# A change to a kernel

A Trainium2 kernel in raw Bass. Each change is traced through the code before it is run; then its result is given, and at the end why.

## The inputs

From the reference program:

~~~python
kernel_name = 'mk_adj_preln_d2_adj_r2_0a3ae3'
_drawn_inputs = setup_inputs
def setup_inputs(seed: int=0):
    np.random.seed(seed)
    _w = jnp.asarray
    def _rec_inputs():
        import jax
        import jax.numpy as jnp
        _gk = jax.random.key(seed)
        x = -9.806e-05 + 1 * jax.random.normal(jax.random.fold_in(_gk, 1), (4096, 64), jnp.float32)
        _a = jax.random.bernoulli(jax.random.fold_in(_gk, 2), 0.000976562, (4096, 4096))
        _a = jnp.logical_or(_a, jnp.swapaxes(_a, -1, -2))
        _a = jnp.logical_or(_a, jnp.eye(4096, dtype=bool))
        adj = _a.astype(jnp.int32)
        return (x, adj)
    x, adj = _rec_inputs()
    def _L0_gnn_setup():
        import jax, jax.numpy as jnp
        import numpy as np
        ALPHA = 0.2
        NEG_BIG = -9000000000000000.0
        key = jax.random.key(seed)
        k1, k2, k3, k4, k5 = jax.random.split(key, 5)
        N, M, F_in, F_out = (4096, 4096, 64, 64)
        item_embs = jax.random.normal(k1, (N, F_in), dtype=jnp.float32)
        entity_embs = jax.random.normal(k2, (M, F_in), dtype=jnp.float32)
        adj = jax.random.randint(k3, (N, M), 0, 2, dtype=jnp.int32)
        W = jax.random.normal(k4, (F_in, F_out), dtype=jnp.float32)
        a = jax.random.normal(k5, (2 * F_out, 1), dtype=jnp.float32)
        return {'item_embs': item_embs, 'entity_embs': entity_embs, 'adj': adj, 'W': W, 'a': a}
    _L0_gnn_all = _L0_gnn_setup()
    _L0_gnn_in = {k: v for k, v in _L0_gnn_all.items() if k in ('entity_embs', 'W', 'a')}
    del _L0_gnn_all
    def _L1_gnn_setup():
        import jax, jax.numpy as jnp
        import numpy as np
        N = 8192
        D = 64
        key = jax.random.key(seed)
        kx, ka = jax.random.split(key)
        x = jax.random.normal(kx, (N, D), dtype=jnp.float32)
        adj = jax.random.randint(ka, (N, N), 0, 2, dtype=jnp.int32)
        return {'x': x, 'adj': adj}
    _L1_gnn_all = _L1_gnn_setup()
    _L1_gnn_in = {k: v for k, v in _L1_gnn_all.items() if k in ()}
    del _L1_gnn_all
    return {'x': x, 'adj': adj, 'L0_gnn_entity_embs': _L0_gnn_in['entity_embs'], 'L0_gnn_W': _L0_gnn_in['W'], 'L0_gnn_a': _L0_gnn_in['a']}
def setup_inputs(seed=0):
    import zlib
    import numpy as np
    out = dict(_drawn_inputs(seed))
    spreads = {}
    factors = {}
    for name, (base, spread) in spreads.items():
        noise = np.random.default_rng([zlib.crc32(name.encode()), seed]).standard_normal(out[name].shape)
        drawn = base * np.exp(spread * noise) if base else spread * noise
        out[name] = jnp.asarray(drawn.astype(out[name].dtype))
    for name, factor in factors.items():
        out[name] = (out[name] * factor).astype(out[name].dtype)
    return out
~~~

## The kernel

This version passes the check below. Parts that the changes do not touch are left out, as marked.

~~~python
from contextlib import ExitStack
import concourse.bass as bass
from concourse import mybir
P = 128
F32 = mybir.dt.float32
BF16 = mybir.dt.bfloat16
FP8 = mybir.dt.float8e4
I32 = mybir.dt.int32
U16 = mybir.dt.uint16
U8 = mybir.dt.uint8
I8 = mybir.dt.int8
ALU = mybir.AluOpType
ACT = mybir.ActivationFunctionType
X = mybir.AxisListType.X
ALPHA = 0.2
EPS = 1e-5
HALF = 512
SUB = HALF // P
HALVES = (1, 1, 2, 2, 2)
CHUNK = 2048
UNIT = 2 * CHUNK
SLOTS = 27
YS = 7
FOUR_FROM = 128
KC = 32
STEPS = 18
SHIFT = 13
BASE = 6
ROUND = 1.5 * 2.0 ** 23
FLOOR = 16.0
EDGE = 56
CODE = 256 - EDGE - 48
SPAN = 46.0
NONE = 128.0
STEP = 8.0
ORDER = ((1, 0), (1, 1), (0, 0), (0, 1), (2, 0), (2, 1), (2, 2), (2, 3), (3, 0), (3, 1), (3, 2), (3, 3),
# ... lines 37 to 39 left out
PIECE_AT = (50, 52, 64, 67, 72, 78, 83, 84, 89, 93, 97, 100, 104, 107, 112, 116, 120)
PIECES = len(PIECE_AT)
VISITS = (1, 3, 7)
OPENS = (0, 2, 4, 8, 12, 16, 22)
PART_AT = (77, 91, 123)
UNDER_WAY = 11
def graph_layers(nc, adj_t, xt, ent, w_t, a_cols, eye, out, N, M, D):
    NB = len(HALVES)
    NH = N // HALF
    NP = NH // 2
    NT = M // P
    IT = N // P
    NQ = NT // 4
    first = [sum(HALVES[:b]) for b in range(NB + 1)]
    chunk0 = [f * NQ for f in first]
    NC = chunk0[NB]
    NC_STEPS = [NT * m // 2 for m in HALVES]
    start_of = [sum(NC_STEPS[:b]) for b in range(NB + 1)]
    STEPS_ALL = start_of[NB]
    def width(b):
        return HALVES[b] * HALF
    def block_at(n):
        b = max(b for b in range(NB) if start_of[b] <= n)
        return b, n - start_of[b]
    def single(b):
        return HALVES[b] == 1
    def pair(b):
        return first[b] // 2
    def cols(b):
        return slice(first[b] % 2 * HALF, first[b] % 2 * HALF + width(b))
    def tiles(b):
        return 4 // HALVES[b]
    def block_of(q):
        return max(b for b in range(NB) if chunk0[b] <= q)
    def step_of(p):
        b = block_of(p)
        return start_of[b] + (p - chunk0[b]) * 2
    def step_past(p):
        return step_of(p) + 2
    def unit_at(b, u):
        return chunk0[b] // 2 + u
    def steps_of(U):
        b = block_of(2 * U)
        return start_of[b] + (2 * U - chunk0[b]) * 2
    def chunks_of(p, j):
        if p == 0:
            return chunk0[0] + j, chunk0[1] + j
        return chunk0[p + 1] + 2 * j, chunk0[p + 1] + 2 * j + 1
    NU = NC // 2
    def last_piece(U):
        return max(v for v, (p, j) in enumerate(ORDER) if 2 * U in chunks_of(p, j) or 2 * U + 1 in chunks_of(p, j))
    def free_at(U):
        v = last_piece(U)
        return max(steps_of(U), PIECE_AT[v] + SUB if v < PIECES else STEPS_ALL)
    free_first = sorted(range(SLOTS), key=free_at)
    slot_of = list(range(SLOTS)) + free_first[:NU - SLOTS]
    def chunk_at(q):
        return slot_of[q // 2], q % 2 * CHUNK
    def landed_of(q):
        return slot_of[q // 2] * 2 + q % 2, 16 * (1 + (q // 2 >= SLOTS))
    SUMS = [None, (0, 0, 0, 1, 2, 3, 5, 6), (7, 9, 12, 14, 15, 18, 22, 23), (30, 30, 32, 38, 39, 43, 41, 52),
            (58, 62, 67, 68, 76, 78, 80, 85)]
    READ = [None] + [s[-1] + 4 for s in SUMS[1:]]
    TURN = [None] + [s[-1] + 2 for s in SUMS[1:]]
    LARGEST = [None] + [t + 3 for t in TURN[1:]]
    VROWS = [None] + [t + 2 for t in TURN[1:]]
    VOUT = [None] + [t + 2 for t in VROWS[1:]]
    SROWS = [None, 0, 20, 14]
    FIN = [dict(den=2, comb=2, back=3, inv=5, bc=5, t=7, e=7, c=9, xc=8, sq=9, var=9, vs=10, hi=13, r=15, mid=15, lo=18)] + [
           dict(den=2, comb=None, back=None, inv=5, bc=4, t=8, e=7, c=8, xc=8, sq=8, var=9, vs=10, hi=12, r=14, mid=14, lo=14)] * (NP - 2)
    LONE, LONE_AT = 3, 13
    NORM = {2: dict(sq=0, var=1, vs=1, dev=4, h=8), 3: dict(sq=2, var=2, vs=3, dev=6, h=10)}
    COLS_AT = (12, 19, 24)
    SUM_IN = [STEPS_ALL - YS, STEPS_ALL - YS + 1]
    ctx = ExitStack()
    with ctx:
        def sb(name, shape, dt):
            return ctx.enter_context(nc.sbuf_tensor(name, shape, dt))
        def ps(name, shape, dt=F32):
            return ctx.enter_context(nc.psum_tensor(name, shape, dt))
        def sem(name):
            return ctx.enter_context(nc.semaphore(name))
# ... lines 122 to 127 left out
        xs = sb("xs", [P, NP, HALF], F32)
        h0 = sb("h0", [P, NP, HALF], F32)
# ... lines 130 to 140 left out
        w8 = sb("w8", [P, P], F32)
# ... lines 142 to 146 left out
        a_sb = sb("a_sb", [D, 2], F32)
# ... lines 148 to 168 left out
        both = mats[:, 4, 0:D]
# ... lines 170 to 176 left out
        wt_sb = num[0:D, 0:2 * D]
# ... lines 178 to 184 left out
        def masks(v, i, s):
            p, j = ORDER[v]
            if p == 0:
                slot, at = chunk_at(chunk0[s] + j)
                at += i * HALF
            else:
                slot, at = chunk_at(chunks_of(p, j)[i // 2])
                at += i % 2 * 2 * HALF + s * HALF
            return am[:, slot, at:at + HALF]
        def diagonal(v):
            p, j = ORDER[v]
            slot, at = chunk_at(chunk0[j % 2] + j) if p == 0 else chunk_at(chunks_of(p, j)[0])
            step = HALF + P if p == 0 else 2 * HALF + P
            at += slot * UNIT + (j % 2 * HALF if p else 0)
            return am_flat[:, at:at + SUB * step].rearrange("p (i k) -> p i k", k=step)[:, :, 0:P]
        def part(k):
            return h0[:, (0, 1, 0)[k]]
        pa = ps("pa", [P, 4, HALF])
        pb = ps("pb", [P, 4, HALF])
        turned = pa[:, 2]
        rowp = pa[:, 3]
        def acc2(b):
            return pb[:, (2, 1)[b % 2]]
        dens = pb[:, 0]
        def gather(v):
            p = ORDER[v][0]
            return pb[:, 3] if v <= VISITS[-1] else (pa[:, 0], pa[:, 1], pb[:, 1], pb[:, 3])[p]
        def bank_s(i):
            return (rowp, turned)[i]
        def bank_t(i):
            return (turned, rowp)[i]
        def bank_n(p):
            return pb[:, (2, 0, 1, 3)[p]]
        esums = pb[:, 3, 0:4 * (D + 1)]
        def bank_c(p):
            return pa[:, 1] if p == 0 else pb[:, 3]
        ld_w = sem("ld_w")
        ld_eye = sem("ld_eye")
        ld_ent = sem("ld_ent")
        ld_x = sem("ld_x")
        ld_late = sem("ld_late")
# ... lines 226 to 235 left out
        w8_ready = sem("w8_ready")
# ... lines 237 to 240 left out
        gtab_ready = sem("gtab_ready")
        tb_ready = sem("tb_ready")
        esum_ps = sem("esum_ps")
        esum_sb = sem("esum_sb")
# ... lines 245 to 249 left out
        var0_sb = sem("var0_sb")
        sd_ready = sem("sd_ready")
        rstd0_ps = sem("rstd0_ps")
        h0_ready = sem("h0_ready")
        s8c_ps = sem("s8c_ps")
        s_col = sem("s_col")
        srow_ps = sem("srow_ps")
        s8_ready = sem("s8_ready")
# ... lines 258 to 260 left out
        um_ready = sem("um_ready")
        vb_ready = sem("vb_ready")
        vrow_ps = sem("vrow_ps")
        vx_ready = sem("vx_ready")
# ... lines 265 to 301 left out
        def unit_of(j):
            return j // 2 + 1
        def natural(p):
            at = slice(p * 2 * SUB, (p + 1) * 2 * SUB)
            return rs.rearrange("p (t d) -> p t d", d=D), at
        OWN = [v for v, (p, j) in enumerate(ORDER) if j // 2 == p]
        def own_at(v):
            return PIECE_AT[v] - 3
        block = ctx.enter_context(nc.Block())
        @block.sync
        def _(sp):
            sp.dma_start(wt_sb, w_t).then_inc(ld_w, 16)
            sp.dma_start(a_sb[:], a_cols).then_inc(ld_w, 16)
            sp.dma_start(enta[:], ent).then_inc(ld_ent, 16)
            sp.dma_start(mats[:], eye).then_inc(ld_eye, 16)
            sp.dma_start(xs[:, 0:2], xt[:, 0:2]).then_inc(ld_x, 16)
            sp.wait_ge(landed[landed_of(chunk0[1] - 1)[0]], landed_of(chunk0[1] - 1)[1])
            sp.dma_start(xs[:, 2:NP], xt[:, 2:NP]).then_inc(ld_late, 16)
            for p in range(NP):
                sp.wait_ge(out_ready, p + 1)
                sp.dma_start(out[p], yp[:, p, 0:HALF]).then_inc(out_done, 16)
            sp.wait_ge(out_done, 16 * NP)
        @block.gpsimd
        def _(pool):
            g = nc.gpsimd
            steps = [0]
            def link(ins):
                steps[0] += 1
                ins.then_inc(pool_chain, 1)
                pool.wait_ge(pool_chain, steps[0])
            def load(q):
                if q // 2 == SLOTS - 2:
                    pool.wait_ge(m2_ready, 1)
                if q >= UNDER_WAY:
                    k, n = landed_of(q - UNDER_WAY)
                    pool.wait_ge(landed[k], n)
                if q // 2 >= SLOTS:
                    U = slot_of[q // 2]
                    pool.wait_ge(coded_ready, U + 1)
                    pool.wait_ge(piece_done, last_piece(U) + 1)
                slot, at = chunk_at(q)
                pool.dma_start(am[:, slot, at:at + CHUNK], adj_t[q]).then_inc(landed[landed_of(q)[0]], 16)
            load(0)
            g.iota(krow, [[1, KC]], base=0, channel_multiplier=0,
                   allow_small_or_imprecise_dtypes=True).then_inc(consts, 1)
            for k in range(P // KC):
                link(g.iota(wk[k * KC:(k + 1) * KC], [[0, 1]], base=1, channel_multiplier=1,
# ... lines 349 to 356 left out
            pool.wait_ge(w1_sb, 1)
            g.tensor_tensor(w8[:], onesf[:], w1c[:].to_broadcast([P, P]), ALU.mult).then_inc(w8_ready, 1)
            pool.wait_ge(wn_sb, 1)
            link(g.tensor_tensor(wn[:], wn[:], half[:], ALU.pow))
            g.tensor_scalar(wn[:], wn[:], 1.001 * D ** 0.5, 0.0, ALU.mult, ALU.add).then_inc(wn_ready, 1)
            pool.wait_ge(ld_eye, 16)
            link(g.tensor_tensor(w8s[:], w1c[:].to_broadcast([P, 2]), mean2, ALU.mult))
            g.tensor_scalar(w8s[:], w8s[:], float(D), 0.0, ALU.mult, ALU.add).then_inc(w8_ready, 1)
            def deviations_first(p):
                pool.wait_ge(var0_sb, p + 1)
                link(g.tensor_scalar(rstd0[:, p], rstd0[:, p], 1.0, EPS, ALU.mult, ALU.add))
                g.tensor_tensor(rstd0[:, p], rstd0[:, p], mhalf[:], ALU.pow).then_inc(sd_ready, 1)
            for q in range(4, UNDER_WAY):
                load(q)
            deviations_first(0)
            deviations_first(1)
            for q in range(UNDER_WAY, 24):
                load(q)
            deviations_first(2)
            deviations_first(3)
            pool.wait_ge(esum_sb, 1)
            def third(k, dst):
                return g.tensor_tensor(dst, esp[:, 0], eyef[:, k:k + 1].to_broadcast([P, D + 1]), ALU.mult)
            w = 2 * (D + 1)
            link(g.tensor_tensor(ta[:, 0:w], ta[:, 0:w], ta[:, w:2 * w], ALU.add))
            link(g.tensor_tensor(esum[:, 0], ta[:, 0:D + 1], ta[:, D + 1:w], ALU.add))
# ... lines 383 to 386 left out
            link(g.tensor_tensor(esum[:, 0], esum[:, 0], esp[:, 0], ALU.subtract))
            link(third(1, esum[:, 1]))
            link(g.tensor_tensor(esp[:, 1], esp[:, 1], esum[:, 1], ALU.add))
            link(g.tensor_copy(esp[:, 0], esum[:, 0]))
            link(third(2, esum[:, 1]))
            g.tensor_tensor(esp[:, 1], esp[:, 1], esum[:, 1], ALU.add).then_inc(esp_ready, 1)
            def deviations(b):
                pool.wait_ge(var_sb, b + 1)
                link(g.tensor_scalar(rstd[:], rstd[:], 1.0, EPS, ALU.mult, ALU.add))
                g.tensor_tensor(rstd[:], rstd[:], mhalf[:], ALU.pow).then_inc(rstd_ready, 1)
            def own(w):
                p, j = ORDER[w]
                pool.wait_ge(eyeb_ready, 1)
                pool.wait_ge(coded_ready, chunks_of(p, j)[j % 2 if p == 0 else 0] // 2 + 1)
                e = diagonal(w)
                g.tensor_tensor(e, e, eyeb[:].unsqueeze(1).to_broadcast([P, SUB, P]), ALU.add,
                                saturate=False).then_inc(own_ready, 1)
            def load_step(q):
                if q // 2 < SLOTS:
                    return max(0, int((q - 24) * 1.4))
                return free_at(slot_of[q // 2])
# ... lines 408 to 421 left out
            deviations(NP - 1)
            for w in OWN[6:]:
                own(w)
        @block.scalar
        def _(act):
            sc = nc.scalar
            act.wait_ge(wrow_ps, 1)
            sc.copy(wrow, turned[:, 0:D]).then_inc(wrow_sb, 1)
            sc.activation(w1c[:], turned[:, D:D + 1], ACT.Copy, scale=1 - ALPHA).then_inc(w1_sb, 1)
            act.wait_ge(wn_ps, 1)
            sc.copy(wn[:], turned[:, D:D + 1]).then_inc(wn_sb, 1)
            act.wait_ge(ld_eye, 16)
            sc.copy(eyeb[:], eyef).then_inc(eyeb_ready, 1)
            def s_rows(p):
                if p == 0:
                    act.wait_ge(tb_ready, 1)
                if p >= 2:
                    act.wait_ge(y_made, start_of[p])
                for i in range(2):
                    act.wait_ge(srow_ps, 2 * p + i + 1)
                    sc.activation(s8b[:, p % 2, i * HALF:(i + 1) * HALF], bank_s(i), ACT.Copy,
                                  scale=delta[:, 1:2]).then_inc(s8_ready, 1)
            def v_rows(b, h):
                i = h - first[b]
                act.wait_ge(vrow_ps, h + 1)
                if b >= 3 and i == 0:
                    act.wait_ge(coded_ready, chunk0[b - 1] // 2)
                    act.wait_ge(lone_ready, b - 1)
                at = h % 2 * HALF
                sc.copy(vx[:, pair(b) % 2, at:at + HALF], bank_s(i)).then_inc(vx_ready, 1)
            def sums_out(b):
                act.wait_ge(pv_done, start_of[b + 1])
# ... lines 454 to 466 left out
            def combined():
                act.wait_ge(comb_ps, 1)
                sc.copy(inv, turned[D:P]).then_inc(inv_in, 1)
                act.wait_ge(comb_ps, 2)
                sc.copy(num[:], pb[:, 3]).then_inc(comb_sb, 1)
            def negatives(b):
                act.wait_ge(a_ready, b + 1)
                sc.activation(tm[:], ta[:], ACT.Relu, scale=-1.0).then_inc(neg_ready, 1)
                act.wait_ge(neg_ready, b + 1)
                sc.activation(tm[:], tm[:], ACT.Exp, scale=-1.0).then_inc(expm_ready, 1)
            def squares(b):
                act.wait_ge(xc_ps, b + 1)
                sc.activation(tm[:], turned, ACT.Square).then_inc(sq_ready, 1)
                sc.activation(ta[:], turned, ACT.Relu).then_inc(relu_ready, 1)
            def variances(b):
                act.wait_ge(var_ps, b + 1)
                if b >= 1:
                    act.wait_ge(hh_ready, b)
                sc.copy(rstd[:], rowp[:, 0:2 * SUB]).then_inc(var_sb, 1)
            def normed_again(b):
                act.wait_ge(hn_ps, b + 1)
                act.wait_ge(rstd_ready, b + 1)
                hh, at = natural(b)
                for c in range(SUB):
                    for s in range(2):
                        k = c * 2 + s
                        e = sc.activation(hh[:, s * SUB + c], turned[:, k * D:(k + 1) * D], ACT.Copy,
                                          scale=rstd[:, k:k + 1])
                e.then_inc(hh_ready, 1)
            def highs(b):
                hh, at = natural(b)
                act.wait_ge(hh_ready, b + 1)
                sc.copy(h3[:, at, 0:D], hh).then_inc(hi_ready, 1)
            def middles(b):
                hh, at = natural(b)
                act.wait_ge(rest_ready, b + 1)
                sc.copy(h3[:, at, D:2 * D], hh).then_inc(mid_ready, 1)
            def move_out(k):
                act.wait_ge(piece_done, VISITS[k] + 1)
                act.wait_ge(a_ready, (1, 2, 2)[k])
                if k == 2:
                    act.wait_ge(part_added, 1)
                sc.copy(part(k), pb[:, 3]).then_inc(part_ready, 1)
            def squares_first(p):
                act.wait_ge(x0_ps, p + 1)
                sc.activation(sq0[:, p], bank_n(p), ACT.Square).then_inc(x0_sq, 1)
                sc.activation(h0[:, p], bank_n(p), ACT.Relu).then_inc(x0_relu, 1)
            def variances_first(p):
                act.wait_ge(var0_ps, p + 1)
                sc.copy(rstd0[:, p].rearrange("p (s c) -> p c s", s=2),
                        rowp[:, p * 2 * SUB:(p + 1) * 2 * SUB].rearrange("p (c s) -> p c s", s=2)
                        ).then_inc(var0_sb, 1)
            def s_cols(pairs):
                at = slice(pairs.start * 2 * SUB, pairs.stop * 2 * SUB)
                act.wait_ge(s8c_ps, pairs.stop)
                sc.copy(s8c[:, at].rearrange("p (u s c) -> p u c s", s=2, c=SUB),
                        bank_c(pairs.start)[:, at].rearrange("p (u c s) -> p u c s", c=SUB, s=2)).then_inc(s_col, 1)
            for p in range(2):
                squares_first(p)
                variances_first(p)
            s_rows(0)
            s_cols(range(0, 1))
            v_rows(0, 0)
            act.wait_ge(esum_ps, 1)
            sc.copy(ta[:, 0:4 * (D + 1)], esums).then_inc(esum_sb, 1)
            for n in range(STEPS_ALL):
                b, jt = block_at(n)
                act.wait_ge(y_made, n + 1)
                m = 2 // HALVES[b]
                for r in range(m):
# ... lines 537 to 578 left out
        def _(dve):
            v = nc.vector
            steps = [0]
            def link(ins):
                steps[0] += 1
                ins.then_inc(dve_chain, 1)
                dve.wait_ge(dve_chain, steps[0])
            def normed(p):
                dve.wait_ge(rstd0_ps, p + 1)
                dve.wait_ge(x0_relu, p + 1)
                v.tensor_tensor(h0[:, p], h0[:, p], bank_n(p), ALU.mult).then_inc(h0_ready, 1)
            dve.wait_ge(ld_w, 32)
            v.tensor_copy(arep, a_sb[:, 1:2].to_broadcast([D, P])).then_inc(arep_ready, 1)
            dve.wait_ge(wrow_sb, 1)
            dve.wait_ge(ld_ent, 16)
# ... lines 594 to 618 left out
            v.tensor_tensor(gtab[:], gtab[:], pw[:].bitcast(F32).unsqueeze(2).to_broadcast([P, NT, KC]),
                            ALU.mult).then_inc(gtab_ready, 1)
            link(v.tensor_scalar(lim[:, 5:6], lim[:, 2:3], 1.0 / ((KC - 1.0) * STEPS), None, ALU.mult))
            link(v.tensor_scalar(lim[:, 6:7], lim[:, 5:6], -1.5 * STEPS + 0.5 - BASE / SHIFT + 0.05, None, ALU.mult))
# ... lines 623 to 637 left out
            def read_sums(b):
                W = width(b)
                k = first[b] % 2
                sums = pa[:, k:k + HALVES[b]].rearrange("p k i -> p (k i)").bitcast(I32)
                dve.wait_ge(g_done, (b + 1) * NQ)
                if b >= 1:
                    dve.wait_ge(gt_ps, first[b])
                link(v.tensor_scalar(gmax[:, 0:W], sums, wk[:], None, ALU.min))
                v.scalar_tensor_tensor(out=gmax[:, 0:W], in0=sums, scalar=2.0 ** -23 / SHIFT, in1=gmax[:, 0:W],
                                       op0=ALU.mult, op1=ALU.add).then_inc(gmax_ready, 1)
            def largest(b, h):
                i = h - first[b]
                dve.wait_ge(gt_ps, h + 1)
                v.tensor_reduce(um[:, i * SUB:(i + 1) * SUB], bank_t(i).rearrange("p (c k) -> p c k", k=P),
                                X, ALU.max).then_inc(um_ready, 1)
            def shifts(b):
                s = HALVES[b] * SUB
                dve.wait_ge(um_ready, first[b + 1])
                dve.wait_ge(s_col, 1 if pair(b) == 0 else 2)
                link(v.tensor_scalar(vq[:, 0, 0:s], um[:, 0:s], lim[:, 5:6], lim[:, 7:8], ALU.mult, ALU.add))
                link(v.tensor_tensor(vq[:, 1, 0:s], vq[:, 0, 0:s], s8c[:, first[b] * SUB:first[b + 1] * SUB], ALU.add))
                link(v.scalar_tensor_tensor(out=vq[:, 2, 0:s], in0=vq[:, 0, 0:s], scalar=ALPHA, in1=vq[:, 1, 0:s],
                                            op0=ALU.mult, op1=ALU.max))
                link(v.tensor_scalar(vq[:, 1, 0:s], vq[:, 2, 0:s], lim[:, 8:9], lim[:, 11:12], ALU.mult, ALU.add))
                link(v.scalar_tensor_tensor(out=vq[:, 0, 0:s], in0=um[:, 0:s], scalar=STEPS / 2.0, in1=vq[:, 1, 0:s],
                                            op0=ALU.is_ge, op1=ALU.mult))
                if b >= 1:
                    dve.wait_ge(vrow_ps, first[b])
                v.tensor_scalar(vb[:, 0:s], vq[:, 0, 0:s], NONE, None, ALU.add).then_inc(vb_ready, 1)
            def codes(b, U, lo, hi):
                t = 2 * tiles(b)
                return v.tensor_tensor(coded[:].bitcast(U16).rearrange("p (t i) -> p t i", t=t)[:, lo:hi],
                                       am[:, slot_of[U]].bitcast(U16).rearrange("p (t i) -> p t i", t=t)[:, lo:hi],
                                       vx[:, pair(b) % 2, cols(b)].bitcast(U16).unsqueeze(1).to_broadcast(
                                           [P, hi - lo, width(b) // 2]), ALU.add)
            def put_codes(b, u):
                U = unit_at(b, u)
                if u == 0:
                    dve.wait_ge(vx_ready, first[b + 1])
                dve.wait_ge(y_made, steps_of(U))
                codes(b, U, 0, 2 * tiles(b)).then_inc(coded_ready, 1)
            def first_codes(k):
                if k == 0:
                    dve.wait_ge(vx_ready, 1)
                    link(codes(0, 0, 0, tiles(0)))
                else:
                    codes(0, 0, tiles(0), 2 * tiles(0)).then_inc(coded_ready, 1)
            def lone_rows(b):
                dve.wait_ge(vx_ready, first[b + 1])
                if b >= 2:
                    dve.wait_ge(pv_done, start_of[b - 1] + LONE_AT + 2)
                v.tensor_scalar(lone[:, cols(b)], vx[0:3, pair(b) % 2, cols(b)], NONE, None,
                                ALU.is_equal).then_inc(lone_ready, 1)
            def inverses(b):
                if b == 0:
                    dve.wait_ge(inv_in, 1)
                else:
                    dve.wait_ge(den_sb, 2 * (b + 2))
                    link(v.tensor_tensor(inv, inv, rs[D:P], ALU.add))
                link(v.transpose(turn32, inv))
                link(v.reciprocal(cols32, cols32))
                v.transpose(inv, turn32).then_inc(inv_sb, 1)
            def weighted(b):
                dve.wait_ge(inv_ps, b + 1)
                if b == 0:
                    dve.wait_ge(comb_sb, 1)
                else:
                    dve.wait_ge(num_sb, 2 * (b + 2))
                    dve.wait_ge(hn_ps, b)
                link(v.tensor_tensor(ta[:], num[:], turned, ALU.mult))
                v.tensor_tensor(ta[:], ta[:], h0[:, b], ALU.add).then_inc(a_ready, 1)
            def rows_on(b):
                dve.wait_ge(expm_ready, b + 1)
                link(v.scalar_tensor_tensor(out=ta[:], in0=ta[:], scalar=0.0, in1=tm[:], op0=ALU.max, op1=ALU.add))
                v.tensor_tensor(xs[:, b], ta[:], xs[:, b], ALU.add).then_inc(c_ready, 1)
            def rows_normed():
                dve.wait_ge(hn_ps, NP)
# ... lines 715 to 731 left out
            def rests(b):
                hh, at = natural(b)
                dve.wait_ge(hi_ready, b + 1)
                v.tensor_tensor(hh, hh, h3[:, at, 0:D], ALU.subtract).then_inc(rest_ready, 1)
            def lasts(b):
                hh, at = natural(b)
                dve.wait_ge(mid_ready, b + 1)
                v.tensor_tensor(h3[:, at, 2 * D:3 * D], hh, h3[:, at, D:2 * D], ALU.subtract).then_inc(h_ready, 1)
            def add_part(k):
                p = ORDER[VISITS[k]][0]
                dve.wait_ge(part_ready, k + 1)
                dve.wait_ge(xc_ps, unit_of(2 * p + 1))
                v.tensor_tensor(xs[:, p], xs[:, p], part(k), ALU.add).then_inc(part_added, 1)
            normed(0)
            dve.wait_ge(eyeb_ready, 1)
            read_sums(0)
            normed(1)
            largest(0, 0)
            shifts(0)
            first_codes(0)
            for n in range(STEPS_ALL):
                b, jt = block_at(n)
                W = width(b)
                c = jt // 2
                if jt == 0:
                    dve.wait_ge(s8_ready, 2 * (pair(b) + 1))
                if n == 2 or n and jt % SUB == 0:
                    dve.wait_ge(coded_ready, unit_at(b, c // 2) + 1)
                if n >= YS:
                    dve.wait_ge(pv_done, n - YS + 1)
                m = 2 // HALVES[b]
                for r in range(m):
# ... lines 764 to 803 left out
            for r in range(2):
                n = STEPS_ALL - 4 + 2 * r
                dve.wait_ge(exp_done, n + 2)
                dve.wait_ge(pv_done, SUM_IN[r] + (2 if SUM_IN[r] % 2 == 0 else 1))
                v.tensor_tensor(yp[:, SUM_IN[r] % YS], yp[:, n % YS], yp[:, (n + 1) % YS], ALU.add).then_inc(y_summed, 1)
            inverses(NP - 1)
# ... lines 810 to 819 left out
        def _(pe):
            t = nc.tensor
            pe.wait_ge(arep_ready, 1)
            t.matmul(turned[:, 0:D], arep, wt_sb[:, 0:D], start=True, stop=True)
            t.matmul(turned[:, D:D + 1], wt_sb, a_sb[:, 0:1], start=True, stop=True).then_inc(wrow_ps, 1)
            pe.wait_ge(w8_ready, 1)
            t.matmul(turned[:, D:D + 1], w8[0:D], w1c[0:D], start=True, stop=True).then_inc(wn_ps, 1)
            def variance(p):
                pe.wait_ge(x0_sq, p + 1)
                if p >= 1:
                    pe.wait_ge(var0_sb, p)
                if p >= 2:
                    pe.wait_ge(vx_ready, 1)
                for c in range(SUB):
                    at = (p * SUB + c) * 2
                    mm = t.matmul(rowp[:, at:at + 2], sq0[:, p, c * P:(c + 1) * P], mean2, start=True, stop=True)
                mm.then_inc(var0_ps, 1)
            def deviation(p):
                pe.wait_ge(sd_ready, p + 1)
                pe.wait_ge(x0_relu, p + 1)
                for c in range(SUB):
                    for s in range(2):
                        k = s * SUB + c
                        mm = t.matmul(bank_n(p)[s * D:(s + 1) * D, c * P:(c + 1) * P],
                                      rstd0[:, p, k:k + 1].to_broadcast([P, D]), eyef,
                                      start=True, stop=True, tile_position=(0, s * D))
                mm.then_inc(rstd0_ps, 1)
            def s_rows(p):
                pe.wait_ge(h0_ready, p + 1)
                pe.wait_ge(w8_ready, 2)
                if p == 0:
                    pe.wait_ge(var0_sb, 2)
                    pe.wait_ge(gtab_ready, 1)
                else:
                    pe.wait_ge(vx_ready, 2 * p)
                    pe.wait_ge(s8_ready, 2 * p)
                if p >= 2:
                    pe.wait_ge(var_sb, p - 1)
                    pe.wait_ge(hh_ready, p - 1)
                for i in range(2):
                    s = i * D
                    t.matmul(bank_s(i), w8[s:s + D], h0[s:s + D, p], start=True, stop=True).then_inc(srow_ps, 1)
            def s_cols(p):
                pe.wait_ge(h0_ready, 1 if p == 0 else NP)
                for c in range(SUB):
                    at = (p * SUB + c) * 2
                    mm = t.matmul(bank_c(p)[:, at:at + 2], h0[:, p, c * P:(c + 1) * P], w8s[:], start=True, stop=True)
                mm.then_inc(s8c_ps, 1)
            def biggest(b, k):
                m, T, W = HALVES[b], tiles(b), width(b)
                for q in range(chunk0[b] + k * m, chunk0[b] + (k + 1) * m):
                    pe.wait_ge(landed[landed_of(q)[0]], landed_of(q)[1])
                if b == 1 and k == 0:
                    pe.wait_ge(s_col, 1)
                if b >= 2 and k == 0:
                    pe.wait_ge(gmax_ready, b)
                for i in range(m):
                    for g in range(4):
                        jt = 4 * k + g
                        slot, at = chunk_at(chunk0[b] + jt // T)
                        at += jt % T * W + i * HALF
                        mm = t.matmul(pa[g * KC:(g + 1) * KC, first[b] % 2 + i], gtab[:, jt],
                                      am[:, slot, at:at + HALF],
                                      start=(k == 0), stop=(k == NQ - 1), tile_position=(0, g * KC))
                mm.then_inc(g_done, 1)
            def turn(b, h):
                i = h - first[b]
                pe.wait_ge(gmax_ready, b + 1)
                pe.wait_ge(s8_ready, 2 * (pair(b) + 1))
                if b >= 1:
                    pe.wait_ge(um_ready, first[b])
                for c in range(SUB):
                    mm = t.transpose(bank_t(i)[:, c * P:(c + 1) * P],
                                     gmax[:, i * HALF + c * P:i * HALF + (c + 1) * P], eyef)
                mm.then_inc(gt_ps, 1)
            def v_rows(b, h):
                i = h - first[b]
                pe.wait_ge(vb_ready, b + 1)
                pe.wait_ge(eyeb_ready, 1)
                pe.wait_ge(um_ready, first[b + 1])
                if b == 1:
                    pe.wait_ge(vx_ready, 1)
                    pe.wait_ge(var0_sb, NP)
                for c in range(SUB):
                    k = i * SUB + c
                    mm = t.matmul(bank_s(i)[:, c * P:(c + 1) * P], vb[:, k:k + 1].to_broadcast([P, P]), eyeb[:],
                                  start=True, stop=True)
                mm.then_inc(vrow_ps, 1)
            def lone_rows(b):
                pe.wait_ge(esp_ready, 1)
                pe.wait_ge(lone_ready, b + 1)
                r = lone[:, cols(b)].rearrange("p (s i) -> p s i", i=HALF)
                for i in range(HALVES[b]):
                    for d in range(0, D, 32):
                        t.matmul(acc2(b)[i * D + d:i * D + d + 32, :], esp[0:3, 1, d:d + 32], r[:, i],
                                 start=False, stop=False, tile_position=(0, i * D + d))
                for i in range(HALVES[b]):
                    t.matmul(dens[i * 32:i * 32 + 1, :], esp[0:3, 1, D:D + 1], r[:, i], start=False, stop=False,
                             tile_position=(0, i * 32))
            def combined():
                pe.wait_ge(den_sb, 4)
                pe.wait_ge(vx_ready, first[3])
                for s in range(2):
                    at = D + 32 * s
# ... lines 924 to 931 left out
            def spread(b):
                pe.wait_ge(inv_sb, b + 1)
                if b + 1 < NP:
                    pe.wait_ge(vx_ready, 2 * (b + 2))
                else:
                    pe.wait_ge(hh_ready, b)
                t.matmul(turned, pick[D:P], inv, start=True, stop=True).then_inc(inv_ps, 1)
            def centred(b):
                pe.wait_ge(c_ready, b + 1)
                t.matmul(turned, centre, xs[:, b], start=True, stop=True).then_inc(xc_ps, 1)
            def variance_again(b):
                pe.wait_ge(sq_ready, b + 1)
                pe.wait_ge(relu_ready, b + 1)
                for c in range(SUB):
                    mm = t.matmul(rowp[:, 2 * c:2 * c + 2], tm[:, c * P:(c + 1) * P], mean2, start=True, stop=True)
                mm.then_inc(var_ps, 1)
                for c in range(SUB):
                    mm = t.transpose(turned[:, c * P:(c + 1) * P], ta[:, c * P:(c + 1) * P], eyef)
                mm.then_inc(hn_ps, 1)
            def rows_turned():
                pe.wait_ge(c_ready, NP)
                for c in range(SUB):
                    mm = t.transpose(turned[:, c * P:(c + 1) * P], xs[:, NP - 1, c * P:(c + 1) * P], eyef)
                mm.then_inc(hn_ps, 1)
            def neighbours(v, i):
# ... lines 957 to 981 left out
                if i == SUB - 1:
                    mm.then_inc(piece_done, 1)
            def column_sums(places):
                for k in places:
                    mm = t.matmul(esums, onesf[:], enta[:, 4 * k:4 * k + 4].rearrange("p t d -> p (t d)"),
                                  start=(k == 0), stop=(k == NT // 4 - 1))
                if NT // 4 - 1 in places:
                    mm.then_inc(esum_ps, 1)
            def centred_first(p):
                if p == 2:
                    pe.wait_ge(ld_late, 16)
                if p == 3:
                    pe.wait_ge(esum_sb, 1)
                t.matmul(bank_n(p), centre, xs[:, p], start=True, stop=True).then_inc(x0_ps, 1)
            pe.wait_ge(ld_eye, 16)
            pe.wait_ge(wrow_sb, 1)
            pe.wait_ge(wn_sb, 1)
            pe.wait_ge(m2_ready, 1)
            t.transpose(turned[0:2, 2 * P:3 * P], m2[:, 0:2], eyef).then_inc(m2t_ps, 1)
            pe.wait_ge(d2_ready, 1)
            pe.wait_ge(consts, 5)
            t.matmul(turned[:, 3 * P:3 * P + 2], onesf[0:2, :], d2[:], start=True, stop=True).then_inc(lim_ps, 1)
            pe.wait_ge(ld_x, 16)
            centred_first(0)
            centred_first(1)
            variance(0)
            pe.wait_ge(gtab_ready, 1)
            biggest(0, 0)
            variance(1)
            biggest(0, 1)
            deviation(0)
            biggest(0, 2)
            s_rows(0)
            s_cols(0)
            for k in range(3, NQ):
                biggest(0, k)
            deviation(1)
            turn(0, 0)
            column_sums(range(0, 4))
            v_rows(0, 0)
            biggest(1, 0)
            column_sums(range(4, NT // 4))
            centred_first(2)
            centred_first(3)
            biggest(1, 1)
            biggest(1, 2)
            for n in range(STEPS_ALL):
                b, jt = block_at(n)
                for b2 in range(1, NB):
                    for k in range(3 if b2 == 1 else 0, NQ):
                        if SUMS[b2][k] == n:
                            biggest(b2, k)
# ... lines 1034 to 1057 left out
                    for d in range(0, D, 32):
                        k = s * D + d
                        t.matmul(acc2(b)[k:k + 32, :], enta[:, at, d:d + 32],
                                 yp[:, n % YS, s * HALF:(s + 1) * HALF],
                                 start=(jt == 0), stop=final, tile_position=(0, k))
                for p, f in NORM.items():
                    if n == f["var"]:
                        variance(p)
                    if n == f["dev"]:
                        deviation(p)
                if n in COLS_AT:
                    s_cols(1 + COLS_AT.index(n))
                for v, at in enumerate(PIECE_AT):
# ... lines 1071 to 1081 left out
                    mm.then_inc(pv_done, 4)
                elif jt % batch == batch - 1 and n < STEPS_ALL - 4:
                    opens = jt == batch - 1
                    if opens:
                        if b >= 1:
                            pe.wait_ge(den_sb, 2 * b)
                        else:
                            pe.wait_ge(h0_ready, 2)
                    for m in range(n - batch + 1, n + 1, 2):
                        for r in range(2):
                            for s in range(2):
                                at = r * D + s * 32
                                mm = t.matmul(dens[at:at + 32, :], onesf[:, 0:32],
                                              yp[:, (m + r) % YS, s * HALF:(s + 1) * HALF],
# ... lines 1096 to 1100 left out
            def pieces(tiles_of):
                for k in tiles_of:
                    neighbours(PIECES + k // SUB, k % SUB)
# ... lines 1104 to 1108 left out
def kernel(x, adj, L0_gnn_entity_embs, L0_gnn_W, L0_gnn_a):
# ... lines 1110 to 1112 left out
    N, D = x.shape
    M = adj.shape[1]
    NT, NP = M // P, N // HALF // 2
# ... lines 1116 to 1142 left out
    ins = {k: nc.dram_tensor(k, v.shape, mybir.dt.from_np(v.dtype), kind="ExternalInput").ap()
           for k, v in arrays.items()}
    out = nc.dram_tensor("out", (NP, P, HALF), F32, kind="ExternalOutput").ap()
# ... lines 1146 to 1150 left out
~~~

## The check

Each version is built for the chip and then run in the instruction-level simulator with its race detector on. The run must end, and the outputs must be finite and agree with the reference within bounds. A version can fail by a data race, a semaphore race, a deadlock, NaN or inf, wrong values, a read of memory that it has not written, or a refusal by the build. The simulator fills memory that was never written with NaN and refuses most reads of bytes that still belong to an earlier tile. The race detector takes semaphore waits and drains, with what follows from them, as order. Queue order serves between TensorE's matmuls and transposes, except in the row-tile case below; on another engine it does not order a compute instruction's write after an earlier compute instruction's read, whatever the distance. It also counts as data races, when nothing orders them, two engines on one PSUM bank and 32-partition quadrant, reads included; two matmuls from different row tiles of one tiling mode into one bank and quadrant; and two Pool instructions in which different Q7 cores both read or both write the same 16 partitions, the cores being counted from each operand's start partition. A wait on an engine's compute instruction covers its earlier compute instructions. Most reads of SBUF or PSUM bytes last written under another tensor's name are refused, padding included.

## Change 1, to the kernel above

~~~diff
--- before.py
+++ after.py
@@ -108,8 +108,8 @@
     FIN = [dict(den=2, comb=2, back=3, inv=5, bc=5, t=7, e=7, c=9, xc=8, sq=9, var=9, vs=10, hi=13, r=15, mid=15, lo=18)] + [
            dict(den=2, comb=None, back=None, inv=5, bc=4, t=8, e=7, c=8, xc=8, sq=8, var=9, vs=10, hi=12, r=14, mid=14, lo=14)] * (NP - 2)
     LONE, LONE_AT = 3, 13
-    NORM = {2: dict(sq=0, var=1, vs=1, dev=4, h=8), 3: dict(sq=2, var=2, vs=3, dev=6, h=10)}
-    COLS_AT = (12, 19, 24)
+    NORM = {1: dict(sq=0, var=1, vs=1, dev=4, h=4), 2: dict(cent=5, sq=5, var=6, vs=6, dev=9, h=9), 3: dict(cent=2, sq=3, var=8, vs=8, dev=11, h=12)}
+    COLS_AT = (16, 19, 23)
     SUM_IN = [STEPS_ALL - YS, STEPS_ALL - YS + 1]
     ctx = ExitStack()
     with ctx:
@@ -214,7 +214,7 @@
         def bank_t(i):
             return (turned, rowp)[i]
         def bank_n(p):
-            return pb[:, (2, 0, 1, 3)[p]]
+            return pb[:, (2, 1, 1, 3)[p]]
         esums = pb[:, 3, 0:4 * (D + 1)]
         def bank_c(p):
             return pa[:, 1] if p == 0 else pb[:, 3]
@@ -310,13 +310,11 @@
         block = ctx.enter_context(nc.Block())
         @block.sync
         def _(sp):
-            sp.dma_start(wt_sb, w_t).then_inc(ld_w, 16)
-            sp.dma_start(a_sb[:], a_cols).then_inc(ld_w, 16)
             sp.dma_start(enta[:], ent).then_inc(ld_ent, 16)
             sp.dma_start(mats[:], eye).then_inc(ld_eye, 16)
-            sp.dma_start(xs[:, 0:2], xt[:, 0:2]).then_inc(ld_x, 16)
+            sp.dma_start(xs[:, 0:1], xt[:, 0:1]).then_inc(ld_x, 16)
             sp.wait_ge(landed[landed_of(chunk0[1] - 1)[0]], landed_of(chunk0[1] - 1)[1])
-            sp.dma_start(xs[:, 2:NP], xt[:, 2:NP]).then_inc(ld_late, 16)
+            sp.dma_start(xs[:, 1:NP], xt[:, 1:NP]).then_inc(ld_late, 16)
             for p in range(NP):
                 sp.wait_ge(out_ready, p + 1)
                 sp.dma_start(out[p], yp[:, p, 0:HALF]).then_inc(out_done, 16)
@@ -369,11 +367,9 @@
             for q in range(4, UNDER_WAY):
                 load(q)
             deviations_first(0)
-            deviations_first(1)
             for q in range(UNDER_WAY, 24):
                 load(q)
-            deviations_first(2)
-            deviations_first(3)
+            deviations_first(1)
             pool.wait_ge(esum_sb, 1)
             def third(k, dst):
                 return g.tensor_tensor(dst, esp[:, 0], eyef[:, k:k + 1].to_broadcast([P, D + 1]), ALU.mult)
@@ -390,6 +386,8 @@
             link(g.tensor_copy(esp[:, 0], esum[:, 0]))
             link(third(2, esum[:, 1]))
             g.tensor_tensor(esp[:, 1], esp[:, 1], esum[:, 1], ALU.add).then_inc(esp_ready, 1)
+            deviations_first(2)
+            deviations_first(3)
             def deviations(b):
                 pool.wait_ge(var_sb, b + 1)
                 link(g.tensor_scalar(rstd[:], rstd[:], 1.0, EPS, ALU.mult, ALU.add))
@@ -425,6 +423,8 @@
         @block.scalar
         def _(act):
             sc = nc.scalar
+            act.dma_start(wt_sb, w_t).then_inc(ld_w, 16)
+            act.dma_start(a_sb[:], a_cols).then_inc(ld_w, 16)
             act.wait_ge(wrow_ps, 1)
             sc.copy(wrow, turned[:, 0:D]).then_inc(wrow_sb, 1)
             sc.activation(w1c[:], turned[:, D:D + 1], ACT.Copy, scale=1 - ALPHA).then_inc(w1_sb, 1)
@@ -432,12 +432,12 @@
             sc.copy(wn[:], turned[:, D:D + 1]).then_inc(wn_sb, 1)
             act.wait_ge(ld_eye, 16)
             sc.copy(eyeb[:], eyef).then_inc(eyeb_ready, 1)
-            def s_rows(p):
+            def s_rows(p, halves=range(2)):
                 if p == 0:
                     act.wait_ge(tb_ready, 1)
                 if p >= 2:
                     act.wait_ge(y_made, start_of[p])
-                for i in range(2):
+                for i in halves:
                     act.wait_ge(srow_ps, 2 * p + i + 1)
                     sc.activation(s8b[:, p % 2, i * HALF:(i + 1) * HALF], bank_s(i), ACT.Copy,
                                   scale=delta[:, 1:2]).then_inc(s8_ready, 1)
@@ -521,12 +521,12 @@
                 act.wait_ge(s8c_ps, pairs.stop)
                 sc.copy(s8c[:, at].rearrange("p (u s c) -> p u c s", s=2, c=SUB),
                         bank_c(pairs.start)[:, at].rearrange("p (u c s) -> p u c s", c=SUB, s=2)).then_inc(s_col, 1)
-            for p in range(2):
-                squares_first(p)
-                variances_first(p)
-            s_rows(0)
+            squares_first(0)
+            variances_first(0)
             s_cols(range(0, 1))
+            s_rows(0, range(0, 1))
             v_rows(0, 0)
+            s_rows(0, range(1, 2))
             act.wait_ge(esum_ps, 1)
             sc.copy(ta[:, 0:4 * (D + 1)], esums).then_inc(esum_sb, 1)
             for n in range(STEPS_ALL):
@@ -745,7 +745,6 @@
             normed(0)
             dve.wait_ge(eyeb_ready, 1)
             read_sums(0)
-            normed(1)
             largest(0, 0)
             shifts(0)
             first_codes(0)
@@ -754,7 +753,7 @@
                 W = width(b)
                 c = jt // 2
                 if jt == 0:
-                    dve.wait_ge(s8_ready, 2 * (pair(b) + 1))
+                    dve.wait_ge(s8_ready, 1 if b == 0 else 2 * (pair(b) + 1))
                 if n == 2 or n and jt % SUB == 0:
                     dve.wait_ge(coded_ready, unit_at(b, c // 2) + 1)
                 if n >= YS:
@@ -828,7 +827,6 @@
                 pe.wait_ge(x0_sq, p + 1)
                 if p >= 1:
                     pe.wait_ge(var0_sb, p)
-                if p >= 2:
                     pe.wait_ge(vx_ready, 1)
                 for c in range(SUB):
                     at = (p * SUB + c) * 2
@@ -844,21 +842,28 @@
                                       rstd0[:, p, k:k + 1].to_broadcast([P, D]), eyef,
                                       start=True, stop=True, tile_position=(0, s * D))
                 mm.then_inc(rstd0_ps, 1)
+            def s_row(p, i):
+                t.matmul(bank_s(i), w8[i * D:(i + 1) * D], h0[i * D:(i + 1) * D, p], start=True,
+                         stop=True).then_inc(srow_ps, 1)
             def s_rows(p):
                 pe.wait_ge(h0_ready, p + 1)
-                pe.wait_ge(w8_ready, 2)
-                if p == 0:
-                    pe.wait_ge(var0_sb, 2)
-                    pe.wait_ge(gtab_ready, 1)
-                else:
-                    pe.wait_ge(vx_ready, 2 * p)
-                    pe.wait_ge(s8_ready, 2 * p)
+                pe.wait_ge(vx_ready, 2 * p)
+                pe.wait_ge(s8_ready, 2 * p)
+                if p == 1:
+                    pe.wait_ge(var0_sb, NP)
                 if p >= 2:
                     pe.wait_ge(var_sb, p - 1)
                     pe.wait_ge(hh_ready, p - 1)
                 for i in range(2):
-                    s = i * D
-                    t.matmul(bank_s(i), w8[s:s + D], h0[s:s + D, p], start=True, stop=True).then_inc(srow_ps, 1)
+                    s_row(p, i)
+            def s_rows_first(i):
+                if i == 0:
+                    pe.wait_ge(h0_ready, 1)
+                    pe.wait_ge(w8_ready, 2)
+                    pe.wait_ge(var0_sb, 1)
+                else:
+                    pe.wait_ge(um_ready, 1)
+                s_row(0, i)
             def s_cols(p):
                 pe.wait_ge(h0_ready, 1 if p == 0 else NP)
                 for c in range(SUB):
@@ -885,7 +890,8 @@
             def turn(b, h):
                 i = h - first[b]
                 pe.wait_ge(gmax_ready, b + 1)
-                pe.wait_ge(s8_ready, 2 * (pair(b) + 1))
+                if b >= 1:
+                    pe.wait_ge(s8_ready, 2 * (pair(b) + 1))
                 if b >= 1:
                     pe.wait_ge(um_ready, first[b])
                 for c in range(SUB):
@@ -988,8 +994,10 @@
                 if NT // 4 - 1 in places:
                     mm.then_inc(esum_ps, 1)
             def centred_first(p):
+                if p == 1:
+                    pe.wait_ge(ld_late, 16)
                 if p == 2:
-                    pe.wait_ge(ld_late, 16)
+                    pe.wait_ge(h0_ready, 2)
                 if p == 3:
                     pe.wait_ge(esum_sb, 1)
                 t.matmul(bank_n(p), centre, xs[:, p], start=True, stop=True).then_inc(x0_ps, 1)
@@ -1003,27 +1011,25 @@
             t.matmul(turned[:, 3 * P:3 * P + 2], onesf[0:2, :], d2[:], start=True, stop=True).then_inc(lim_ps, 1)
             pe.wait_ge(ld_x, 16)
             centred_first(0)
-            centred_first(1)
             variance(0)
             pe.wait_ge(gtab_ready, 1)
             biggest(0, 0)
-            variance(1)
             biggest(0, 1)
             deviation(0)
             biggest(0, 2)
-            s_rows(0)
             s_cols(0)
+            s_rows_first(0)
             for k in range(3, NQ):
                 biggest(0, k)
-            deviation(1)
+            column_sums(range(0, 3))
             turn(0, 0)
-            column_sums(range(0, 4))
+            column_sums(range(3, 7))
             v_rows(0, 0)
+            s_rows_first(1)
             biggest(1, 0)
-            column_sums(range(4, NT // 4))
-            centred_first(2)
-            centred_first(3)
             biggest(1, 1)
+            centred_first(1)
+            column_sums(range(7, NT // 4))
             biggest(1, 2)
             for n in range(STEPS_ALL):
                 b, jt = block_at(n)
@@ -1061,6 +1067,8 @@
                                  yp[:, n % YS, s * HALF:(s + 1) * HALF],
                                  start=(jt == 0), stop=final, tile_position=(0, k))
                 for p, f in NORM.items():
+                    if n == f.get("cent"):
+                        centred_first(p)
                     if n == f["var"]:
                         variance(p)
                     if n == f["dev"]:
@@ -1085,8 +1093,6 @@
                     if opens:
                         if b >= 1:
                             pe.wait_ge(den_sb, 2 * b)
-                        else:
-                            pe.wait_ge(h0_ready, 2)
                     for m in range(n - batch + 1, n + 1, 2):
                         for r in range(2):
                             for s in range(2):
~~~

### Trace

1. The diff in order.
- `NORM` gains pair 1 and `cent` keys, with new steps. `COLS_AT` becomes (16, 19, 23).
- `bank_n(1)` moves from `pb[:, 0]` to `pb[:, 1]`.
- sync: the `wt_sb` and `a_sb` loads move to the scalar queue. `ld_x` covers pair 0, `ld_late` pairs 1 to 3.
- Pool: `deviations_first(1)` moves after the loads up to 23, and 2 and 3 move after `esp_ready`.
- scalar: `s_rows` takes halves. The opening order becomes `s_cols`, row 0, `v_rows(0, 0)`, row 1.
- vector: `normed(1)` leaves the opening. The wait on `s8_ready` for b = 0 drops to 1.
- tensor: `variance(1)` waits for `vx_ready`. `s_rows` is split into `s_row` and `s_rows_first`. `turn` drops its `s8_ready` wait for b = 0. `centred_first` gets new waits and places, `column_sums` is split anew, and the opening of `dens` drops `h0_ready, 2`.

2. Constants. M = 4096 gives NT = 32 and NQ = 8. `start_of` = [0, 16, 32, 64, 96] and STEPS_ALL = 128. `chunk0` = [0, 8, 16, 32, 48]. `turned` is `pa[:, 2]`; `rowp` is `pa[:, 3]`.

3. Loads. `wt_sb` and `a_sb` go out on the scalar queue and add 16 each to `ld_w`; vector waits for 32, so both have landed. `xs` pair 0 is read after `ld_x` 16. Pair 1 is read by `centred_first(1)` after `ld_late` 16, and pairs 2 and 3 follow it on the same queue. The sync wait is on chunk 7, which Pool loads without needing any pair. This closes.

4. `dens` is `pb[:, 0]`. With `bank_n` = banks 2, 1, 1, 3, no normalisation touches bank 0, so the dropped `h0_ready, 2` wait guards nothing. `acc2(0)` is bank 2, read by `normed(0)`; tensor waits for `h0_ready` 1 in `s_cols(0)` before the loop. Pairs 1 and 2 share bank 1, and `centred_first(2)` waits for `h0_ready` 2. This closes.

5. `rowp` in the opening. Tensor order: `variance(0)`, `s_cols(0)`, `s_rows_first(0)`, `biggest(0, 3..7)`, `turn(0, 0)`, `v_rows(0, 0)`. `s_rows_first(0)` waits for `var0_sb` 1, so the earlier scalar read of `rowp` is over. It then writes `bank_s(0)` = `rowp`, which scalar reads with `sc.activation(s8b[:, p % 2, ...], bank_s(i), ...)`, incrementing `s8_ready` to 1.

Next `v_rows(0, 0)` writes `bank_s(0)`, the same `rowp`. Does any wait cover scalar's read? Its waits are `vb_ready` 1, `eyeb_ready` 1 and `um_ready` 1; the `b == 1` waits do not apply. `eyeb_ready` comes from an earlier scalar instruction.

6. Following `vb_ready`: vector's `shifts(0)` waits for `um_ready` 1 and `s_col` 1. `s_col` comes from scalar's `s_cols(range(0, 1))`. The new scalar order is `s_cols(range(0, 1))` and then `s_rows(0, range(0, 1))`. A wait on `s_col` covers scalar's earlier instructions, but the row read comes after it.

`um_ready` comes from `largest(0, 0)`, which waits for `gt_ps` 1. `turn(0, 0)` waits for `gmax_ready` 1, and its old `s8_ready` 2 wait now applies only when `b >= 1`. `read_sums(0)` waits for `g_done` 8. None of these passes through `s8_ready`. The first vector wait on `s8_ready` is at `jt == 0` in the loop, after `shifts(0)`. `biggest(0, k)` waits only for loads; `column_sums` waits for nothing.

So scalar's read of `rowp` and tensor's `v_rows(0, 0)` write of `rowp` are unordered: same bank, all quadrants, same bytes. In the old text `turn` waited for `s8_ready` 2, and that wait closed it. The Trainium skill's PSUM page says the hardware does not arbitrate two engines on one bank and quadrant, and asks for a semaphore guard.

7. Row 1. `s_rows_first(1)` waits for `um_ready` 1, so `largest` has read `turned`. Scalar reads it for `s8_ready` 2, and `turn(1, 1)` keeps its wait for 2. This closes. `variance(1)` waits for `vx_ready` 1, which covers the row 0 read and the `v_rows` read of `rowp`. This closes as well.

8. `x0_ps` in the loop. `centred_first` increments it in queue order: pairs 0 and 1 before the loop (2), pair 3 at `cent=2` (3), pair 2 at `cent=5` (4). `squares_first(3)` has `act.wait_ge(x0_ps, p + 1)`, that is 4, and its place is `sq=3`. Can tensor reach step 5 while scalar is held at step 3?

The tensor matmuls of step 4 read `yp[:, n % YS]`, whose exponentials scalar makes (`exp_done`). The scalar loop body and the tensor wait are left out (lines 537 to 578 and 1034 to 1057). On the printed structure, scalar held at step 3 never issues exponentials 4 and 5, so tensor cannot reach step 5 and the fourth increment never comes. That is a cycle.

9. A second place of that kind: `normed(2)` at `h=9` needs `rstd0_ps` 3 from `deviation(2)` at tensor step 9. `TURN[1]` = 6 + 2 = 8, and `turn(1, 1)` needs `gmax_ready` 2 from `read_sums(1)`, whose `READ[1]` = 6 + 4 = 10. Vector held at 9 does not reach 10, and tensor held at 8 does not reach 9. The call sites are left out, but the names point to a second cycle. `normed(1)` with `dev=4, h=4` is safe if vector makes y of step 4 first; the visible top of the loop has no `normed` before it.

10. Pool. `deviations_first(2)` and `deviations_first(3)` now come after `esp_ready`, and still precede the loads from chunk 24 on. `biggest(2, 4)` at step 15 is the first to need chunk 24, after `var=8`, so this move alone adds no cycle. `esp_ready` depends on `esum_sb`, which scalar gives before its loop.

11. `COLS_AT`. `s_cols(1)` at step 16 writes `pb[:, 3]` after `h0_ready` 4, so `bank_n(3)` has been read. `acc2(1)` opens bank 1 at step 16; its y values follow `normed(2)` on the vector queue, so the wait on their completion covers that read, as far as the printed lines show.

12. Weighing. Two faults stand. The `rowp` race lies before the loop: nothing links scalar's read for `s8_ready` 1 to `v_rows(0, 0)`, whatever the schedule, and both accesses execute. The stall from the `x0_ps` count comes at scalar step 3, later in the run. The race is therefore met first, and a data race is the forecast. The main doubt is whether the stalled run would be reported ahead of it.

Verdict before the run: it fails with a data race (chance of passing: 3 in 100).

### Result

The version failed with a data race.

~~~text
PsumBankConflict: PSUM bank conflict (core 0): PE WRITE(pa) and the earlier Activation READ(pa) both use PSUM bank 3, partitions 0-31, and nothing orders them: the earlier instruction is Activation instruction #11 and engine PE is only synchronized with Activation instructions through #10.
Prior Instruction I-331 : ACT Activation wait:S[srow_ps]>=1 out=[dt.float32@s8b_set:[[2048, 128], [1, 512]]] in=[dt.float32@pa_set+1536:[[2048, 128], [1, 512]], 0, dt.float32@delta_set+1:[[2, 128], [1, 1]], 0] func=ActivationFunctionType.Copy  update:S[s8_ready]++1
Current Instruction I-1619 :  PE Matmult wait:S[um_ready]>=1 out=[dt.float32@pa_set+1536:[[2048, 128], [1, 128]]] in=[dt.bfloat16@eyeb_set:[[128, 128], [1, 128]], dt.bfloat16@vb_set:[[8, 128], [0, 128]]] start_tensor_calc=True stop_tensor_calc=True tile_size=(128, 128) tile_position=(0, 0) 
~~~

## Trying a fix

Step 6 found this: I-331 is the scalar row read giving s8_ready 1, and I-1619 is v_rows(0, 0) overwriting PSUM bank 3. Tensor needs that count first. Steps 8 and 9 name stalls in NORM; x0_sq also counts pair 3 for variance(2). Reordered steps mend both.

~~~diff
--- before.py
+++ after.py
@@ -109,5 +109,5 @@
            dict(den=2, comb=None, back=None, inv=5, bc=4, t=8, e=7, c=8, xc=8, sq=8, var=9, vs=10, hi=12, r=14, mid=14, lo=14)] * (NP - 2)
     LONE, LONE_AT = 3, 13
-    NORM = {1: dict(sq=0, var=1, vs=1, dev=4, h=4), 2: dict(cent=5, sq=5, var=6, vs=6, dev=9, h=9), 3: dict(cent=2, sq=3, var=8, vs=8, dev=11, h=12)}
+    NORM = {1: dict(sq=0, var=1, vs=1, dev=4, h=5), 2: dict(cent=5, sq=6, var=6, vs=7, dev=9, h=11), 3: dict(cent=6, sq=7, var=8, vs=8, dev=11, h=12)}
     COLS_AT = (16, 19, 23)
     SUM_IN = [STEPS_ALL - YS, STEPS_ALL - YS + 1]
@@ -904,4 +904,6 @@
                 pe.wait_ge(eyeb_ready, 1)
                 pe.wait_ge(um_ready, first[b + 1])
+                if b == 0:
+                    pe.wait_ge(s8_ready, 1)
                 if b == 1:
                     pe.wait_ge(vx_ready, 1)
~~~

The new wait orders the row read before v_rows(0, 0), and its increment needs only the earlier row matmul. Pair 2 now precedes pair 3 in every count, and normed(2) follows read_sums(1) at step 10, which biggest(2, 0) at tensor step 7 needs. The risk is in the left-out call sites and in what shares memory with sq0, now written later. A pass is somewhat more likely than not. Chance of passing: 66 in 100.

The patched version passed the check.

The run confirms that waiting for `s8_ready` 1 before `v_rows(0, 0)` cures the race; the patched version was not run on a chip. The `s8_ready` wait was not run without the `NORM` edit, so the stalls and the `x0_sq` miscount, guessed from left-out call sites, stay unproven. The `NORM` edit gives up the early `cent=2` and `h=9`. The forecast's "needs only the earlier row matmul" is false: scalar also waits for `tb_ready` 1. `turn` could carry the wait instead.

## Why change 1 failed

The rule that decides is in the check's text: two engines on one PSUM bank and quadrant must be ordered, reads included. Before the change two things protected the row read: `turn`'s wait for `s8_ready` 2, and scalar's order, `s_rows(0)` before `s_cols`, by which `s_col` covered it.

The hazard is real on a chip: the Trainium skill's PSUM page says such collisions raise an error and mostly give colliding readers wrong data, and an early write would replace the row. The tensor work in between may make an overlap rare; not run.

The trace in hindsight. The forecast was right, by the real cause. Steps 5 and 6 decided it, and their finding holds: no wait of `v_rows(0, 0)` reaches the row read.

Step 9 is wrong about where tensor would be held. The printed `biggest(2, 0)`, at tensor step `SUMS[2][0]` = 7, already waits for `gmax_ready` 2, so tensor would not reach step 8 before `read_sums(1)`.

Steps 8 and 9 rest on left-out call sites, and neither run settles them: the first stopped at the race, and the patched version has neither pattern. It centres pair 2 at `cent=5` and pair 3 at `cent=6`, and puts `normed(2)` at `h=11`, after `READ[1]` = 10. Step 12's doubt about report order is settled: the race was reported.

To carry over. When a change reorders one engine's reads or drops a wait elsewhere, recheck each later overwrite of those PSUM banks: a semaphore incremented before the moved read does not cover it.
